# A change to a kernel

A Trainium2 kernel in raw Bass. Each change is traced through the code before it is run; then its result is given, and at the end why.

## The inputs

From the reference program:

~~~python
kernel_name = 'mk_decoder_postln_d1_seqx_r8_4bc967'
~~~

The reference program's inputs, by name, type and shape:

~~~text
x: float32 [32, 64, 512]
ctx_4096: float32 [32, 64, 512]
L0_xattn_Wq: float32 [512, 64]
L0_xattn_Wk: float32 [512, 64]
L0_xattn_Wv: float32 [512, 64]
L0_xattn_Wo: float32 [64, 512]
L0_xattn_bo: float32 [64]
L0_xattn_g: float32 [1, 64, 1]
L0_ffn_w_gate: float32 [1376, 512]
L0_ffn_w_up: float32 [1376, 512]
L0_ffn_w_down: float32 [512, 1376]
~~~

## The kernel

This version passes the check below. Parts that the changes do not touch are left out, as marked.

~~~python
import itertools
import math
from contextlib import ExitStack
import concourse.bass as bass
from concourse import mybir
from concourse.bass import ds
ALU = mybir.AluOpType
ACT = mybir.ActivationFunctionType
F32 = mybir.dt.float32
BF16 = mybir.dt.bfloat16
FP16 = mybir.dt.float16
FP8 = mybir.dt.float8e4
# ... lines 13 to 15 left out
P = 128
class Chain:
    def __init__(self, eng, sem):
        self.eng, self.sem, self.count = eng, sem, 0
# ... lines 20 to 25 left out
def decoder_kernel(nc, x, ctx_in, Wq, Wk, Wv, Wo, bo, g, w_gate, w_up, w_down, out):
    B, C, L = x.shape
# ... lines 28 to 30 left out
    FFN = w_gate.shape[0]
    GRP = 32
    T = B * C // P
    NJ = HID // P
    NT = L // P
    KT = L // P
    FT = (FFN + P - 1) // P
    FR = FFN - (FT - 1) * P
    GX, GH = L // GRP, FFN // GRP
    CH = [(0, 15 * GRP), (15 * GRP, 14 * GRP), (29 * GRP, 14 * GRP)]
    NC = len(CH)
    SCALE = float(DH) ** -0.5
    TINY = 2.0 ** math.floor(math.log2(1e-30))
    LG = L // 4
    CL = 16
    CHUNKS = LG // CL
    with ExitStack() as stack:
        def sb(name, shape, dt=F32):
            return stack.enter_context(nc.sbuf_tensor(name, shape, dt))
        def sem(name):
            return stack.enter_context(nc.semaphore(name))
        banks = stack.enter_context(nc.psum_tensor("banks", [P, 8, 512], F32))
        bank = [banks[:, i] for i in range(8)]
        ident = sb("ident", [P, P])
        ident_bf = sb("ident_bf", [P, P], BF16)
        wg_area = sb("wg_area", [P, KT * FFN // 2])
        wgT = wg_area[:].bitcast(BF16).rearrange("p (k f) -> p k f", k=KT)
        wuT = sb("wuT", [P, KT, FFN], BF16)
        wdT = sb("wdT", [P, FT, L], BF16)
# ... lines 60 to 99 left out
        both_x = big[:, 0:2 * T * L].rearrange("p (n l) -> p n l", n=B)
        x_pairs = big[:, 0:2 * T * L].rearrange("p (s t l) -> p t s l", s=2, t=T)
        x_by_batch = (x_pairs[0:C], x_pairs[C:P, :, ::-1])
        xt = cut(T * L).rearrange("p (t l) -> p t l", t=T)
        xsw = cut(T * L).rearrange("p (t l) -> p t l", t=T)
        xq = cut(C * LG).rearrange("p (c l) -> p c l", c=C)
        off = T * L
        EK = cut(4 * NJ * L).rearrange("p (s b j n) -> p s b j n", s=2, b=2, j=NJ)
# ... lines 108 to 125 left out
        PTs = cut(2 * NJ * L).rearrange("p (b j n) -> p b j n", b=2, j=NJ)
        aw_at = off
        Ysb = cut(L)
        Ysq = cut(L)
        xqb = cut(T * L // 2).bitcast(BF16).rearrange("p (t l) -> p t l", t=T)
        xy = cut(L)
        x8 = cut(L // 4).bitcast(FP8)
        xk = [cut(GX) for _ in range(3)]
        xqT = cut(L).bitcast(BF16).rearrange("p (s k t) -> p s k t", s=2, k=KT)
        aw_end = off
        wst = cut(2 * L).rearrange("p (s n) -> p s n", s=2)
        w8 = cut(L // 4).bitcast(FP8)
        wbf = cut(L // 2).bitcast(BF16)
# ... lines 139 to 141 left out
        ctxs = cut(2 * L).rearrange("p (s n) -> p s n", s=2)
# ... lines 143 to 162 left out
        off = T * L
# ... lines 164 to 166 left out
        assert off <= T * L + 4 * NJ * L
        off = T * L + 4 * NJ * L
        hq = cut(FFN).bitcast(BF16).rearrange("p (s n) -> p s n", s=2)
        hqT = cut(FT * P).bitcast(BF16).rearrange("p (s f t) -> p s f t", s=2, f=FT)
        yo = cut(2 * L).rearrange("p (s n) -> p s n", s=2)
        xo = cut(2 * L).rearrange("p (s n) -> p s n", s=2)
        assert off <= T * L + 4 * (NJ * L + NT * HID)
# ... lines 174 to 176 left out
        s.aw_scaled = sem("aw_scaled")
        s.aw_shifted = sem("aw_shifted")
        s.aw_clipped = sem("aw_clipped")
        s.aw_quantized = sem("aw_quantized")
        s.w_scaled = sem("w_scaled")
# ... lines 182 to 187 stand in the diff
        s.wo_copied = sem("wo_copied")
        s.b_ready = sem("b_ready")
        s.b_copied = sem("b_copied")
        s.g8_ready = sem("g8_ready")
        s.x_loaded = [sem(f"x_loaded_{piece}") for piece in range(4)]
# ... lines 193 to 207 left out
        s.ctx_loaded = [sem(f"ctx_loaded_{slot}") for slot in range(2)]
# ... lines 209 to 217 left out
        s.tr_ready = sem("tr_ready")
        s.tr_copied = sem("tr_copied")
# ... lines 220 to 232 left out
        s.x2_ready = sem("x2_ready")
        s.x1_var = sem("x1_var")
        s.x1_rstd = sem("x1_rstd")
        s.x2_var = sem("x2_var")
        s.x2_rstd = sem("x2_rstd")
# ... lines 238 to 243 stand in the diff
        s.h_inv_ready = sem("h_inv_ready")
        s.hy_ready = sem("hy_ready")
        s.h_clipped = sem("h_clipped")
        s.hq_ready = sem("hq_ready")
        s.down_part = sem("down_part")
        s.down_added = sem("down_added")
        s.out_ready = sem("out_ready")
        s.out_stored = [sem(f"out_stored_{slot}") for slot in range(2)]
        s.dve_chain = sem("dve_chain")
        s.pool_chain = sem("pool_chain")
        s.aw_loaded = [sem(f"aw_loaded_{slot}") for slot in range(3)]
        s.w_loaded = [sem(f"w_loaded_{slot}") for slot in range(2)]
# ... lines 256 to 258 left out
        DN = L // P
        AW = DN + 3
        WF = AW - DN
        ITEMS = 2 * (FT - WF)
        def aw_cols(a):
            return FFN if a < DN else 2 * L
        def item_rows(k):
            return P if k < ITEMS - 2 else FR
        def groups(a):
            return a.rearrange("p (g k) -> p g k", k=GRP)
        def spread(a, n):
# ... lines 270 to 312 stand in the diff
        tr_no = {}
        for t, group in first_groups:
            tr_no[t, group] = len(tr_no)
        for f in range(5, T - 3):
            for behind, group in slot_groups:
                if f - behind in tiles:
                    tr_no[f - behind, group] = len(tr_no)
        for t, group in middle_groups:
            tr_no[t, group] = len(tr_no)
        for u in range(7, 9):
            for behind, group in turn_groups:
                if u - behind in tiles:
                    tr_no[u - behind, group] = len(tr_no)
        for t, group in last_groups:
            tr_no[t, group] = len(tr_no)
        def aw_group(a):
            return (a, "d1") if a < DN else (a - DN, "gu")
        aw_last = tr_no[aw_group(AW - 1)]
        block = stack.enter_context(nc.Block())
        @block.sync
        def _(sp):
            def load_x(piece):
                sp.dma_start(xt[:, 4 * piece:4 * piece + 4], x_tok[:, 4 * piece:4 * piece + 4]).then_inc(s.x_loaded[piece], 16)
            def load_xq(j):
                sp.dma_start(xq[B * j:B * j + B], x[:, :, LG * j:LG * j + LG]).then_inc(s.xq_loaded, 16)
            def load_aw(a):
                if a >= 3:
                    sp.wait_ge(s.aw_clipped, a - 2)
                if a < DN:
                    sp.dma_start(awst[:, a % 3], w_down[P * a:P * a + P, :]).then_inc(s.aw_loaded[a % 3], 16)
                else:
                    r = P * (a - DN)
                    sp.dma_start(awst[:, a % 3, 0:L], w_gate[r:r + P, :]).then_inc(s.aw_loaded[a % 3], 16)
                    sp.dma_start(awst[:, a % 3, L:2 * L], w_up[r:r + P, :]).then_inc(s.aw_loaded[a % 3], 16)
            def load_ctx(t):
                if t >= 2:
                    sp.wait_ge(s.tr_ready, tr_no[t - 2, "ctx"] + 1)
                    sp.wait_ge(s.klog_ready, 8 * t - 8)
                sp.dma_start(ctxs[:, t % 2], ctx_tok[t]).then_inc(s.ctx_loaded[t % 2], 16)
            def load_item(k):
                if k >= 2:
# ... lines 354 to 359 stand in the diff
            for piece in range(4):
                load_x(piece)
            for h in range(2):
                sp.dma_start(wqn[:, :, C * h:C * h + C], Wq.rearrange("(t p) c -> p t c", p=P)).then_inc(s.small_loaded, 16)
            for h in range(2):
                sp.dma_start(wkn[:, :, C * h:C * h + C], Wk.rearrange("(t p) c -> p t c", p=P)).then_inc(s.small_loaded, 16)
            sp.dma_start(wvn, Wv.rearrange("(t p) c -> p t c", p=P)).then_inc(s.small_loaded, 16)
            sp.dma_start(won, Wo).then_inc(s.small_loaded, 16)
            for h in range(2):
                sp.dma_start(bo2[C * h:C * h + C, :], bo.rearrange("(c a) -> c a", a=1)).then_inc(s.small_loaded, 16)
                sp.dma_start(g8[C * h:C * h + C, :], g.rearrange("a c b -> (a c) b")).then_inc(s.small_loaded, 16)
# ... lines 371 to 374 left out
            for t in range(2):
                load_ctx(t)
            for a in range(DN, AW):
                load_aw(a)
            for t in range(2, T):
# ... lines 380 to 390 stand in the diff
        def _(pool):
            ch = Chain(pool, s.pool_chain)
            ch.link(pool.memset(ident[:], 0.0))
            ch.link(pool.affine_select(out=ident[:], in_=ident[:], compare_op=ALU.not_equal, fill=1.0, base=0,
                                       pattern=[[-1, P]], channel_multiplier=1))
            pool.tensor_copy(ident_bf[:], ident[:]).then_inc(s.consts, 1)
# ... lines 397 to 417 left out
            def dequant_aw(a):
                n = aw_cols(a)
                pool.wait_ge(s.aw_clipped, a + 1)
                if a >= 2:
                    pool.wait_ge(s.tr_ready, tr_no[aw_group(a - 2)] + 1)
                pool.tensor_tensor(groups(awbf[:, a % 2, 0:n]), groups(aw8[:, 0:n]),
                                  spread(aw_scale[:, a % 3, 0:n // GRP], n // GRP), ALU.mult).then_inc(s.aw_quantized, 1)
            def shift_item(k):
                n = item_rows(k)
# ... lines 427 to 773 left out
        def _(dve):
            ch = Chain(dve, s.dve_chain)
            def group_max(amax, src):
                ch.link(dve.tensor_reduce(amax, groups(src), X, ALU.max, apply_absolute_value=True))
# ... lines 778 to 792 left out
            def scale_item(k):
                n = item_rows(k)
                dve.wait_ge(s.w_loaded[k % 2], 16 * (k // 2) + 16)
                if k >= 2:
                    dve.wait_ge(s.w_quantized, k - 1)
                group_max(w_amax[0:n, k % 2], wst[0:n, k % 2]).then_inc(s.w_scaled, 1)
            def clip_item(k):
                n = item_rows(k)
                dve.wait_ge(s.w_shifted, k + 1)
                if k:
                    dve.wait_ge(s.w_quantized, k)
                to_fp8(w8[0:n], wst[0:n, k % 2]).then_inc(s.w_clipped, 1)
            def dequant_item(k):
# ... lines 806 to 812 stand in the diff
                dve.wait_ge(s.x_loaded[piece], 16)
                dve.tensor_copy(xsw[C:P, 4 * piece:4 * piece + 4], xt[0:C, 4 * piece:4 * piece + 4]
                                ).then_inc(s.swapped_down, 1)
            def shift_scores(c):
                dve.wait_ge(s.scores_ready, c + 1)
# ... lines 818 to 840 left out
            def ln_stats(src, st, mv, done):
                ch.link(dve.bn_stats(st[:], src))
# ... lines 843 to 850 left out
            def q_shift(f, i):
                if f >= 2 and i == 0:
                    dve.wait_ge(s.tr_ready, tr_no[f - 2, "p13"] + 1)
# ... lines 854 to 896 left out
            def scale_x(t):
                dve.wait_ge(s.x2_ready, t + 1)
                if t:
                    dve.wait_ge(s.xq_ready, t)
                group_max(xk[0], xt[:, t, :]).then_inc(s.x_scaled, 1)
            def quantize_x(t):
                dve.wait_ge(s.x_shifted, t + 1)
                ch.link(to_fp8(x8, xy))
                dve.tensor_tensor(groups(xqb[:, t]), groups(x8), spread(xk[2], GX), ALU.mult).then_inc(s.xq_ready, 1)
            def multiply_h(u, c):
                c0, w = CH[c]
                m = NC * u + c
# ... lines 909 to 911 left out
            def scale_hidden(u):
                dve.wait_ge(s.h_ready, NC * u + NC)
# ... lines 914 to 923 left out
            def dequant_hidden(u):
                dve.wait_ge(s.h_clipped, u + 1)
                if u >= 2:
                    dve.wait_ge(s.tr_ready, tr_no[u - 2, "h1"] + 1)
                else:
                    dve.wait_ge(s.tr_ready, tr_no[T - 1, "p13"] + 1)
# ... lines 930 to 1521 left out
        def _(act):
            def copy(dst, src):
                return act.activation(dst, src, ACT.Copy)
            def copy_project(w):
                act.wait_ge(s.proj_transposed, w + 1)
                copy((WqT, WkT)[w][:], bank[4 + w][:]).then_inc(s.proj_copied, 1)
            def copy_wo():
                act.wait_ge(s.wo_transposed, 1)
                copy(woT, bank[4][:, 0:NJ * C].rearrange("p (t c) -> p t c", t=NJ)).then_inc(s.wo_copied, 1)
            def copy_b():
                act.wait_ge(s.b_ready, 1)
                for h in range(2):
                    act.activation(Bs[:, :, C * h:C * h + C], bank[5 + h][:, 0:NJ * C].rearrange("p (j o) -> p j o", j=NJ),
                                   ACT.Copy, scale=SCALE).then_inc(s.b_copied, 1)
            def copy_down(a, r):
                n = tr_no[a, f"d{r}"]
                act.wait_ge(s.tr_ready, n + 1)
                src = bank[4 + n % 2].bitcast(BF16).rearrange("p (f o) -> p f o", o=P)
                o0 = slice(P * a, P * a + P)
                if r == 0:
                    copy(wdT[:, 0:8, o0], src).then_inc(s.tr_copied, 1)
                else:
                    copy(wdT[:, 8:FT - 1, o0], src[:, 0:FT - 9])
                    copy(wdT[0:FR, FT - 1, o0], src[0:FR, FT - 9]).then_inc(s.tr_copied, 1)
            def copy_gu(f):
                n = tr_no[f, "gu"]
                act.wait_ge(s.tr_ready, n + 1)
# ... lines 1549 to 1560 stand in the diff
            def spread_probs(c):
                act.wait_ge(s.pT_ready, c + 1)
                if c == 0:
                    act.wait_ge(s.consts, 4)
                if c >= 2:
# ... lines 1566 to 1574 left out
            def exp_k(f, i, par):
                if f >= 2 and i == 0:
                    act.wait_ge(s.tr_ready, tr_no[f - 2, f"k3{par}"] + 1)
# ... lines 1578 to 1584 left out
            def copy_ctx(t):
                n = tr_no[t, "ctx"]
                act.wait_ge(s.tr_ready, n + 1)
# ... lines 1588 to 1591 left out
                copy(ctxT, bank[4 + n % 2].rearrange("p (i c) -> p i c", i=NT)).then_inc(s.tr_copied, 1)
            def copy_k(t, i, par):
                n = tr_no[t, f"k{i}{par}"]
                act.wait_ge(s.tr_ready, n + 1)
# ... lines 1596 to 1599 left out
                copy(ET[:, par, i % 2], bank[4 + n % 2]).then_inc(s.tr_copied, 1)
            def copy_p(t, par, j):
                n = tr_no[t, f"p{par}{j}"]
                act.wait_ge(s.tr_ready, n + 1)
                if t and par == 0:
                    act.wait_ge(s.y_done, 4 * t - 3 + j)
                copy(PTs[:, par, j], bank[4 + n % 2]).then_inc(s.tr_copied, 1)
# ... lines 1607 to 1612 left out
            def copy_a(t):
# ... lines 1614 to 1616 left out
                copy(ATs, bank[6][:]).then_inc(s.at_copied, 1)
            def bias_y(t):
                act.wait_ge(s.y_done, 4 * t + 4)
                if t:
                    act.wait_ge(s.x2_added, t)
# ... lines 1622 to 1634 stand in the diff
                act.wait_ge(s.gu_ready, m + 1)
                if u >= 4:
                    act.wait_ge(s.h_clipped, u - 3)
                act.activation(hs[:, u % 4, c0:c0 + w], bank[2 * (m % 2)][:, 0:w], ACT.Silu).then_inc(s.silu_ready, 1)
            def copy_h(u, r):
                n = tr_no[u, f"h{r}"]
                act.wait_ge(s.tr_ready, n + 1)
                if u >= 2:
                    act.wait_ge(s.down_part, 2 * u + r - 3)
                src = bank[4 + n % 2].bitcast(BF16).rearrange("p (f n) -> p f n", n=P)
                if r == 0:
                    copy(hqT[:, u % 2, 0:6], src[:, 0:6]).then_inc(s.tr_copied, 1)
                else:
                    copy(hqT[:, u % 2, 6:FT - 1], src[:, 0:FT - 7])
                    copy(hqT[0:FR, u % 2, FT - 1], src[0:FR, FT - 7]).then_inc(s.tr_copied, 1)
# ... lines 1650 to 1690 left out
            exp_k(0, 3, 0)
            norm_x1(0)
            copy_down(2, 0)
            copy_ctx(0)
            exp_k(0, 3, 1)
# ... lines 1696 to 1702 stand in the diff
            exp_k(1, 0, 0)
            exp_k(1, 0, 1)
            copy_down(3, 1)
            norm_x1(1)
            copy_k(0, 1, 0)
# ... lines 1708 to 1743 left out
            copy_k(1, 1, 1)
            exp_k(2, 1, 1)
            exp_q(1, 3)
            bias_y(0)
            exp_k(2, 2, 0)
# ... lines 1749 to 1755 stand in the diff
            copy_k(1, 3, 1)
            copy_p(1, 0, 0)
            copy_p(1, 1, 0)
            exp_k(2, 3, 0)
            copy_a(1)
# ... lines 1761 to 1805 left out
            copy_p(2, 1, 3)
            exp_k(4, 0, 1)
            exp_q(3, 3)
            copy_k(3, 1, 0)
            bias_y(2)
# ... lines 1811 to 1817 stand in the diff
            copy_k(3, 3, 0)
            exp_q(4, 1)
            copy_k(3, 3, 1)
            exp_k(4, 2, 0)
            exp_k(4, 2, 1)
# ... lines 1823 to 1852 left out
            copy_k(4, 3, 1)
            norm_x2(2)
            exp_k(5, 2, 0)
            exp_k(5, 2, 1)
            copy_p(4, 0, 0)
# ... lines 1858 to 1864 stand in the diff
            exp_k(5, 3, 1)
            copy_p(4, 1, 1)
            copy_p(4, 0, 2)
            copy_k(5, 0, 0)
            norm_x1(6)
# ... lines 1870 to 1878 left out
            for f in range(5, T - 6):
# ... lines 1880 to 1886 left out
                exp_q(f + 1, 1)
                copy_k(f, 3, 1)
                exp_k(f + 1, 2, 0)
                exp_k(f + 1, 2, 1)
                copy_p(f, 0, 0)
# ... lines 1892 to 1898 stand in the diff
                exp_k(f + 1, 3, 1)
                norm_x2(f - 2)
                copy_p(f, 1, 1)
                copy_p(f, 0, 2)
                copy_k(f + 1, 0, 0)
# ... lines 1904 to 1921 left out
            copy_k(T - 6, 3, 1)
            exp_k(T - 5, 2, 0)
            exp_k(T - 5, 2, 1)
            copy_p(T - 6, 0, 0)
# ... lines 1926 to 1932 stand in the diff
            exp_k(T - 5, 3, 1)
            norm_x2(8)
            copy_p(T - 6, 1, 1)
            copy_p(T - 6, 0, 2)
# ... lines 1937 to 1956 left out
            copy_k(T - 5, 3, 1)
            exp_k(T - 4, 2, 0)
            exp_k(T - 4, 2, 1)
            copy_p(T - 5, 0, 0)
# ... lines 1961 to 1967 stand in the diff
            exp_k(T - 4, 3, 1)
            norm_x2(9)
            copy_p(T - 5, 1, 1)
            copy_p(T - 5, 0, 2)
# ... lines 1972 to 1991 left out
            copy_k(T - 4, 3, 0)
            copy_k(T - 4, 3, 1)
            exp_k(T - 3, 3, 0)
            copy_p(T - 4, 0, 0)
# ... lines 1996 to 2002 stand in the diff
            copy_p(T - 4, 1, 1)
            copy_p(T - 4, 0, 2)
            exp_q(T - 3, 2)
            exp_q(T - 3, 3)
# ... lines 2007 to 2022 left out
            exp_k(T - 2, 2, 0)
            copy_p(T - 3, 0, 0)
            norm_x1(T - 1)
            copy_k(T - 3, 3, 0)
# ... lines 2027 to 2033 stand in the diff
            exp_k(T - 2, 3, 0)
            exp_k(T - 2, 3, 1)
            copy_p(T - 3, 1, 1)
            copy_p(T - 3, 0, 2)
            copy_a(T - 3)
# ... lines 2039 to 2051 stand in the diff
            copy_k(T - 2, 2, 0)
            exp_q(T - 1, 0)
            exp_k(T - 1, 1, 0)
            exp_k(T - 1, 1, 1)
            bias_y(T - 3)
# ... lines 2057 to 2064 left out
            copy_p(T - 2, 1, 0)
            copy_ctx(T - 1)
            copy_p(T - 2, 0, 1)
            exp_q(T - 1, 2)
            copy_p(T - 2, 1, 1)
# ... lines 2070 to 2076 stand in the diff
            copy_p(T - 2, 1, 3)
            copy_k(T - 1, 0, 0)
# ... lines 2079 to 2092 stand in the diff
            copy_p(T - 1, 0, 1)
            silu(0, 0)
            copy_p(T - 1, 1, 1)
            copy_a(T - 1)
            copy_p(T - 1, 0, 2)
            silu(0, 1)
            copy_p(T - 1, 1, 2)
            silu(0, 2)
            copy_p(T - 1, 0, 3)
            copy_p(T - 1, 1, 3)
            bias_y(T - 1)
# ... lines 2104 to 2117 stand in the diff
            norm_x2(T - 1)
            copy_h(0, 1)
            silu(4, 0)
# ... lines 2121 to 2147 stand in the diff
                silu(u - 2, 2)
                silu(u - 1, 0)
# ... lines 2150 to 2161 stand in the diff
            silu(9, 2)
            silu(T - 6, 0)
            copy_h(7, 1)
# ... lines 2165 to 2173 stand in the diff
            result(6)
            silu(T - 5, 2)
            silu(T - 4, 0)
            copy_h(9, 0)
            silu(T - 4, 1)
# ... lines 2179 to 2195 stand in the diff
            silu(T - 1, 0)
            silu(T - 1, 1)
            copy_h(T - 5, 1)
            copy_h(T - 4, 0)
            silu(T - 1, 2)
# ... lines 2201 to 2214 left out
        def _(pe):
# ... lines 2216 to 2236 left out
            def transpose_down(a, r):
                n = tr_no[a, f"d{r}"]
                if r == 0:
                    pe.wait_ge(s.aw_quantized, a + 1)
                if n >= 2:
                    pe.wait_ge(s.tr_copied, n - 1)
                else:
                    pe.wait_ge(s.b_copied, 2)
                o = bank[4 + n % 2].bitcast(BF16)
                f0, f1 = ((0, 8), (8, FT))[r]
                for f in range(f0, f1):
                    m = P if f < FT - 1 else FR
                    last = pe.transpose(o[0:m, P * (f - f0):P * (f - f0) + P], awbf[:, a % 2, P * f:P * f + m], ident_bf[:])
                last.then_inc(s.tr_ready, 1)
            def transpose_gu(f):
                n = tr_no[f, "gu"]
                a = DN + f
                pe.wait_ge(s.aw_quantized, a + 1)
                pe.wait_ge(s.tr_copied, n - 1)
# ... lines 2256 to 2272 stand in the diff
                    pe.wait_ge(s.swapped_up, 4)
                    pe.wait_ge(s.swapped_down, 4)
                if c >= 2:
                    pe.wait_ge(s.scores_shifted, c - 1)
                for l in range(CL):
# ... lines 2278 to 2283 left out
            def messages(c, h):
# ... lines 2285 to 2288 left out
                if c == 1 and h == 0:
                    pe.wait_ge(s.b_copied, 2)
# ... lines 2291 to 2320 left out
            def transpose_ctx(t):
                n = tr_no[t, "ctx"]
                pe.wait_ge(s.ctx_loaded[t % 2], 16 * (t // 2) + 16)
                if n >= 2:
                    pe.wait_ge(s.tr_copied, n - 1)
                else:
                    pe.wait_ge(s.b_copied, 2)
                for i in range(NT):
                    last = pe.transpose(bank[4 + n % 2][:, P * i:P * i + P], ctxs[:, t % 2, P * i:P * i + P], ident[:])
                last.then_inc(s.tr_ready, 1)
            def transpose_k(t, i, par):
                n = tr_no[t, f"k{i}{par}"]
                if i == 0:
                    pe.wait_ge(s.k_exp_done, 8 * t + 7 + par)
                if n >= 2:
                    pe.wait_ge(s.tr_copied, n - 1)
                else:
                    pe.wait_ge(s.b_copied, 2)
# ... lines 2339 to 2341 left out
                last.then_inc(s.tr_ready, 1)
            def transpose_p(t, par, j):
                n = tr_no[t, f"p{par}{j}"]
                if j == 0:
                    pe.wait_ge(s.p_ready, 8 * t + 7 + par)
                pe.wait_ge(s.tr_copied, n - 1)
# ... lines 2348 to 2350 left out
                last.then_inc(s.tr_ready, 1)
            def a_product(t, i):
                if i == 0:
                    pe.wait_ge(s.tr_copied, tr_no[t, "ctx"] + 1)
# ... lines 2355 to 2358 left out
                pe.wait_ge(s.tr_copied, tr_no[t, f"k{i}1"] + 1)
# ... lines 2360 to 2377 left out
            def y_product(t, j):
                if j == 0:
                    pe.wait_ge(s.gt_copied, 2 * t + 2)
                pe.wait_ge(s.tr_copied, max(tr_no[t, f"p0{j}"], tr_no[t, f"p1{j}"]) + 1)
# ... lines 2382 to 2391 left out
            def spread_rn(t):
                pe.wait_ge(s.y_rn, t + 1)
                for i in range(NT):
                    for par in range(2):
                        last = pe.matmul(bank[7][C * par:C * par + C, P * i:P * i + P],
# ... lines 2397 to 2415 stand in the diff
                    pe.wait_ge(s.q_shifted, 4 * T)
                else:
                    pe.wait_ge(s.h_ready, m - 1)
                for o, wT in ((bank[2 * (m % 2)], wgT), (bank[2 * (m % 2) + 1], wuT)):
                    for f in range(KT):
                        last = pe.matmul(o[:, 0:w], xqT[:, u % 2, f], wT[:, f, c0:c0 + w],
                                         start=(f == 0), stop=(f == KT - 1))
                last.then_inc(s.gu_ready, 1)
            def transpose_h(u, r):
                n = tr_no[u, f"h{r}"]
                pe.wait_ge(s.hq_ready, u + 1)
                pe.wait_ge(s.tr_copied, n - 1)
                f0, f1 = ((0, 6), (6, FT))[r]
                o = bank[4 + n % 2].bitcast(BF16)
                for f in range(f0, f1):
                    m = P if f < FT - 1 else FR
                    last = pe.transpose(o[0:m, P * (f - f0):P * (f - f0) + P], hq[:, u % 2, P * f:P * f + m], ident_bf[:])
                last.then_inc(s.tr_ready, 1)
            def down(u, r):
                pe.wait_ge(s.tr_copied, tr_no[u, f"h{r}"] + 1)
# ... lines 2436 to 2482 left out
            k_logits(0, 3)
            transpose_down(2, 0)
            transpose_ctx(0)
            q_logits(0, 0)
            transpose_down(2, 1)
# ... lines 2488 to 2494 stand in the diff
            q_logits(0, 2)
            a_product(0, 0)
            transpose_k(0, 1, 0)
            k_logits(1, 1)
            q_logits(0, 3)
# ... lines 2500 to 2536 left out
            y_product(0, 2)
            y_product(0, 3)
            k_logits(2, 2)
            q_logits(2, 1)
            transpose_k(1, 2, 0)
# ... lines 2542 to 2548 stand in the diff
            transpose_k(1, 3, 1)
            k_logits(2, 3)
            transpose_p(1, 0, 0)
            transpose_p(1, 1, 0)
            a_product(1, 3)
# ... lines 2554 to 2605 left out
            transpose_k(3, 1, 0)
            y_product(2, 2)
            y_product(2, 3)
            transpose_k(3, 1, 1)
            k_logits(4, 1)
# ... lines 2611 to 2617 stand in the diff
            k_logits(4, 2)
            q_logits(4, 2)
            sum_squares(2)
            transpose_k(3, 3, 1)
            a_product(3, 2)
# ... lines 2623 to 2634 left out
            for f in range(5, T - 3):
# ... lines 2636 to 2654 left out
                k_logits(f, 2)
                q_logits(f, 2)
                transpose_k(f - 1, 3, 1)
                sum_squares(f - 2)
                a_product(f - 1, 2)
# ... lines 2660 to 2666 stand in the diff
                transpose_ctx(f)
                q_logits(f, 3)
                transpose_p(f - 1, 1, 1)
                transpose_p(f - 1, 0, 2)
                g_product(f - 1)
# ... lines 2672 to 2692 left out
            q_logits(T - 3, 2)
            k_logits(T - 3, 3)
            transpose_k(T - 4, 3, 1)
            sum_squares(T - 5)
            a_product(T - 4, 2)
# ... lines 2698 to 2704 stand in the diff
            q_logits(T - 3, 3)
            transpose_p(T - 4, 1, 1)
            transpose_p(T - 4, 0, 2)
            g_product(T - 4)
            transpose_k(T - 3, 0, 0)
# ... lines 2710 to 2727 left out
            k_logits(T - 2, 2)
            q_logits(T - 2, 2)
            transpose_p(T - 3, 0, 0)
            transpose_k(T - 3, 3, 0)
            sum_squares(T - 4)
# ... lines 2733 to 2739 stand in the diff
            a_product(T - 3, 3)
            transpose_p(T - 3, 1, 1)
            transpose_p(T - 3, 0, 2)
            spread_rn(T - 4)
            q_logits(T - 1, 0)
            transpose_p(T - 3, 1, 2)
# ... lines 2746 to 2759 stand in the diff
            transpose_p(T - 3, 1, 3)
            k_logits(T - 1, 1)
            transpose_k(T - 2, 2, 0)
            q_logits(T - 1, 1)
            transpose_k(T - 2, 2, 1)
# ... lines 2765 to 2773 left out
            transpose_p(T - 2, 1, 0)
            a_product(T - 2, 3)
            transpose_ctx(T - 1)
            transpose_p(T - 2, 0, 1)
            k_logits(T - 1, 3)
# ... lines 2779 to 2785 stand in the diff
            transpose_p(T - 2, 0, 3)
            y_product(T - 2, 0)
            transpose_p(T - 2, 1, 3)
            y_product(T - 2, 1)
            transpose_k(T - 1, 0, 0)
            transpose_k(T - 1, 0, 1)
            y_product(T - 2, 2)
# ... lines 2793 to 2799 stand in the diff
            y_product(T - 2, 3)
# ... lines 2801 to 2807 stand in the diff
            transpose_p(T - 1, 1, 0)
            transpose_p(T - 1, 0, 1)
            gate_up(0, 0)
            spread_rn(T - 2)
            transpose_p(T - 1, 1, 1)
# ... lines 2813 to 2816 left out
            gate_up(0, 2)
            transpose_p(T - 1, 0, 3)
            transpose_p(T - 1, 1, 3)
            y_product(T - 1, 0)
            y_product(T - 1, 1)
# ... lines 2822 to 2828 stand in the diff
            gate_up(2, 0)
# ... lines 2830 to 2837 stand in the diff
            transpose_h(0, 1)
            gate_up(3, 2)
            gate_up(4, 0)
            down(0, 0)
            down(0, 1)
# ... lines 2843 to 2849 stand in the diff
            gate_up(5, 0)
            transpose_h(2, 0)
# ... lines 2852 to 2858 stand in the diff
            down(3, 0)
# ... lines 2860 to 2866 stand in the diff
            gate_up(7, 0)
            for u in range(7, 9):
                transpose_h(u - 3, 1)
# ... lines 2870 to 2895 stand in the diff
            gate_up(T - 5, 2)
            down(8, 0)
            down(8, 1)
            transpose_h(9, 0)
# ... lines 2900 to 2910 stand in the diff
            gate_up(T - 3, 2)
# ... lines 2912 to 2918 stand in the diff
            down(T - 6, 0)
            down(T - 6, 1)
            gate_up(T - 1, 0)
            transpose_h(T - 4, 0)
# ... lines 2923 to 2957 left out
~~~

## The check

Each version is built for the chip and then run in the instruction-level simulator with its race detector on. The run must end, and the outputs must be finite and agree with the reference within bounds. A version can fail by a data race, a semaphore race, a deadlock, NaN or inf, wrong values, a read of memory that it has not written, or a refusal by the build. The simulator fills memory that was never written with NaN and refuses most reads of bytes that still belong to an earlier tile.

## Change 1, to the kernel above

~~~diff
--- before.py
+++ after.py
@@ -182,6 +182,7 @@
         s.w_shifted = sem("w_shifted")
         s.w_clipped = sem("w_clipped")
         s.w_quantized = sem("w_quantized")
+        s.w_transposed = sem("w_transposed")
         s.proj_transposed = sem("proj_transposed")
         s.proj_copied = sem("proj_copied")
         s.wo_transposed = sem("wo_transposed")
@@ -238,6 +239,7 @@
         s.x_scaled = sem("x_scaled")
         s.x_shifted = sem("x_shifted")
         s.xq_ready = sem("xq_ready")
+        s.x_transposed = [sem(f"x_transposed_{slot}") for slot in range(2)]
         s.gu_ready = sem("gu_ready")
         s.silu_ready = sem("silu_ready")
         s.h_ready = sem("h_ready")
@@ -270,43 +272,43 @@
             return a.unsqueeze(2).to_broadcast([a.shape[0], n, GRP])
         tiles = range(T)
         first_groups = (
-            (0, "d0"), (0, "d1"), (1, "d0"), (1, "d1"), (2, "d0"), (0, "ctx"), (2, "d1"), (0, "k00"), (0, "w"),
+            (0, "d0"), (0, "d1"), (1, "d0"), (1, "d1"), (2, "d0"), (0, "ctx"), (2, "d1"), (0, "k00"),
             (3, "d0"), (0, "k01"), (3, "d1"), (0, "k10"), (0, "k11"), (0, "k20"), (0, "k21"), (0, "k30"),
             (0, "k31"), (0, "gu"), (1, "gu"), (1, "ctx"), (1, "k00"), (1, "k01"), (0, "p00"), (0, "p10"),
             (0, "p01"), (1, "k10"), (0, "p11"), (0, "p02"), (0, "p12"), (0, "p03"), (2, "gu"), (0, "p13"),
-            (1, "k11"), (1, "k20"), (1, "k21"), (1, "w"), (1, "k30"), (1, "k31"), (1, "p00"), (1, "p10"),
+            (1, "k11"), (1, "k20"), (1, "k21"), (1, "k30"), (1, "k31"), (1, "p00"), (1, "p10"),
             (1, "p01"), (1, "p11"), (1, "p02"), (2, "k00"), (1, "p12"), (2, "k01"), (2, "ctx"), (1, "p03"),
             (1, "p13"), (2, "k10"), (2, "k11"), (2, "k20"), (2, "k21"), (2, "p00"), (2, "k30"), (2, "k31"),
             (2, "p10"), (2, "p01"), (3, "ctx"), (2, "p11"), (2, "p02"), (3, "k00"), (2, "p12"), (3, "k01"),
-            (2, "p03"), (2, "p13"), (3, "k10"), (3, "k11"), (3, "k20"), (2, "w"), (3, "k21"), (3, "k30"),
+            (2, "p03"), (2, "p13"), (3, "k10"), (3, "k11"), (3, "k20"), (3, "k21"), (3, "k30"),
             (3, "k31"), (3, "p00"), (3, "p10"), (3, "p01"), (4, "ctx"), (3, "p11"), (3, "p02"), (4, "k00"),
         )
         slot_groups = (
             (2, "p12"), (1, "k01"), (2, "p03"), (2, "p13"), (1, "k10"), (1, "k11"), (1, "k20"), (1, "k21"),
-            (1, "k30"), (1, "k31"), (1, "p00"), (1, "p10"), (2, "w"), (1, "p01"), (0, "ctx"), (1, "p11"),
+            (1, "k30"), (1, "k31"), (1, "p00"), (1, "p10"), (1, "p01"), (0, "ctx"), (1, "p11"),
             (1, "p02"), (0, "k00"),
         )
         middle_groups = (
             (T - 5, "p12"), (T - 4, "k01"), (T - 5, "p03"), (T - 5, "p13"), (T - 4, "k10"), (T - 4, "k11"),
             (T - 4, "k20"), (T - 4, "k21"), (T - 4, "k30"), (T - 4, "k31"), (T - 4, "p00"), (T - 4, "p10"),
-            (T - 5, "w"), (T - 4, "p01"), (T - 3, "ctx"), (T - 4, "p11"), (T - 4, "p02"), (T - 3, "k00"),
+            (T - 4, "p01"), (T - 3, "ctx"), (T - 4, "p11"), (T - 4, "p02"), (T - 3, "k00"),
             (T - 4, "p12"), (T - 3, "k01"), (T - 4, "p03"), (T - 4, "p13"), (T - 3, "k10"), (T - 3, "k11"),
             (T - 3, "k20"), (T - 3, "k21"), (T - 3, "p00"), (T - 3, "k30"), (T - 3, "p10"), (T - 3, "k31"),
-            (T - 4, "w"), (T - 3, "p01"), (T - 3, "p11"), (T - 3, "p02"), (T - 3, "p12"), (T - 2, "ctx"),
-            (T - 2, "k00"), (0, "x"), (T - 2, "k01"), (T - 2, "k10"), (T - 3, "p03"), (1, "x"), (T - 2, "k11"),
+            (T - 3, "p01"), (T - 3, "p11"), (T - 3, "p02"), (T - 3, "p12"), (T - 2, "ctx"),
+            (T - 2, "k00"), (T - 2, "k01"), (T - 2, "k10"), (T - 3, "p03"), (T - 2, "k11"),
             (T - 3, "p13"), (T - 2, "k20"), (T - 2, "k21"), (T - 2, "k30"), (T - 2, "p00"), (T - 2, "k31"),
-            (T - 2, "p10"), (T - 1, "ctx"), (T - 2, "p01"), (T - 2, "p11"), (T - 2, "p02"), (T - 3, "w"),
+            (T - 2, "p10"), (T - 1, "ctx"), (T - 2, "p01"), (T - 2, "p11"), (T - 2, "p02"),
             (T - 2, "p12"), (T - 2, "p03"), (T - 2, "p13"), (T - 1, "k00"), (T - 1, "k01"), (T - 1, "k10"),
-            (T - 1, "k11"), (T - 2, "w"), (T - 1, "k20"), (T - 1, "k21"), (T - 1, "k30"), (T - 1, "k31"),
-            (T - 1, "w"), (T - 1, "p00"), (T - 1, "p10"), (T - 1, "p01"), (T - 1, "p11"), (T - 1, "p02"),
-            (T - 1, "p12"), (T - 1, "p03"), (T - 1, "p13"), (2, "x"), (3, "x"), (4, "x"), (0, "h0"), (0, "h1"),
-            (1, "h0"), (1, "h1"), (5, "x"), (2, "h0"), (2, "h1"), (6, "x"), (3, "h0"), (3, "h1"), (7, "x"),
+            (T - 1, "k11"), (T - 1, "k20"), (T - 1, "k21"), (T - 1, "k30"), (T - 1, "k31"),
+            (T - 1, "p00"), (T - 1, "p10"), (T - 1, "p01"), (T - 1, "p11"), (T - 1, "p02"),
+            (T - 1, "p12"), (T - 1, "p03"), (T - 1, "p13"), (0, "h0"), (0, "h1"),
+            (1, "h0"), (1, "h1"), (2, "h0"), (2, "h1"), (3, "h0"), (3, "h1"),
             (4, "h0"),
         )
-        turn_groups = ((3, "h1"), (-1, "x"), (2, "h0"))
+        turn_groups = ((3, "h1"), (2, "h0"))
         last_groups = (
-            (6, "h1"), (T - 6, "x"), (7, "h0"), (7, "h1"), (T - 5, "x"), (8, "h0"), (T - 4, "x"), (8, "h1"),
-            (9, "h0"), (9, "h1"), (T - 3, "x"), (T - 2, "x"), (T - 6, "h0"), (T - 6, "h1"), (T - 1, "x"),
+            (6, "h1"), (7, "h0"), (7, "h1"), (8, "h0"), (8, "h1"),
+            (9, "h0"), (9, "h1"), (T - 6, "h0"), (T - 6, "h1"),
             (T - 5, "h0"), (T - 5, "h1"), (T - 4, "h0"), (T - 4, "h1"), (T - 3, "h0"), (T - 3, "h1"),
             (T - 2, "h0"), (T - 2, "h1"), (T - 1, "h0"), (T - 1, "h1"),
         )
@@ -354,6 +356,17 @@
                     sp.wait_ge(s.w_clipped, k - 1)
                 r, n = P * (WF + k // 2), item_rows(k)
                 sp.dma_start(wst[0:n, k % 2], (w_gate, w_up)[k % 2][r:r + n, :]).then_inc(s.w_loaded[k % 2], 16)
+            def transpose_item(k):
+                sp.wait_ge(s.w_quantized, k + 1)
+                if k == 0:
+                    sp.wait_ge(s.b_copied, 2)
+                r, m = P * (WF + k // 2), item_rows(k)
+                sp.dma_start_transpose((wgT, wuT)[k % 2][:, :, r:r + m], wbf[0:m]).then_inc(s.w_transposed, 16)
+            def transpose_x(u):
+                sp.wait_ge(s.xq_ready, u + 1)
+                if u >= 2:
+                    sp.wait_ge(s.gu_ready, NC * u - NC)
+                sp.dma_start_transpose(xqT[:, u % 2], xqb[:, u]).then_inc(s.x_transposed[u % 2], 16)
             load_aw(0)
             for k in range(2):
                 load_item(k)
@@ -380,11 +393,18 @@
                 if t < ITEMS:
                     load_item(t)
                 load_ctx(t)
-            for k in range(T, ITEMS):
-                load_item(k)
+                transpose_item(t - 2)
+            transpose_x(0)
+            transpose_x(1)
+            transpose_item(T - 2)
+            transpose_item(T - 1)
+            for u in range(2, 8):
+                transpose_x(u)
             for u in range(T):
                 sp.wait_ge(s.out_ready, u + 1)
                 sp.dma_start(out_tok[u], xo[:, u % 2]).then_inc(s.out_stored[u % 2], 16)
+                if u + 8 < T:
+                    transpose_x(u + 8)
             for slot in range(2):
                 sp.wait_ge(s.out_stored[slot], 8 * T)
         @block.gpsimd
@@ -806,7 +826,7 @@
                 n = item_rows(k)
                 dve.wait_ge(s.w_clipped, k + 1)
                 if k:
-                    dve.wait_ge(s.tr_ready, tr_no[k - 1, "w"] + 1)
+                    dve.wait_ge(s.w_transposed, 16 * k)
                 dve.tensor_tensor(groups(wbf[0:n]), groups(w8[0:n]), spread(w_scale[0:n, k % 2], GX), ALU.mult
                                   ).then_inc(s.w_quantized, 1)
             def swap_down(piece):
@@ -1549,12 +1569,6 @@
                 src = bank[4 + n % 2].bitcast(BF16).rearrange("p (w k r) -> p w k r", w=2, k=KT)
                 copy(wgT[:, :, P * f:P * f + P], src[:, 0])
                 copy(wuT[:, :, P * f:P * f + P], src[:, 1]).then_inc(s.tr_copied, 1)
-            def copy_item(k):
-                n = tr_no[k, "w"]
-                act.wait_ge(s.tr_ready, n + 1)
-                r, m = P * (WF + k // 2), item_rows(k)
-                src = bank[4 + n % 2].bitcast(BF16)[:, 0:KT * P].rearrange("p (k r) -> p k r", k=KT)
-                copy((wgT, wuT)[k % 2][:, :, r:r + m], src[:, :, 0:m]).then_inc(s.tr_copied, 1)
             def swap_up(piece):
                 act.wait_ge(s.x_loaded[piece], 16)
                 copy(xsw[0:C, 4 * piece:4 * piece + 4], xt[C:P, 4 * piece:4 * piece + 4]).then_inc(s.swapped_up, 1)
@@ -1622,13 +1636,6 @@
                 else:
                     act.wait_ge(s.tr_ready, aw_last + 1)
                 act.activation(Ysb, bank[7][:], ACT.Identity, bias=bo2[:, 0:1]).then_inc(s.y_biased, 1)
-            def copy_xT(u):
-                n = tr_no[u, "x"]
-                act.wait_ge(s.tr_ready, n + 1)
-                if u >= 2:
-                    act.wait_ge(s.gu_ready, NC * u - NC)
-                copy(xqT[:, u % 2], bank[4 + n % 2].bitcast(BF16)[:, 0:L].rearrange("p (k n) -> p k n", k=KT)
-                     ).then_inc(s.tr_copied, 1)
             def silu(u, c):
                 c0, w = CH[c]
                 m = NC * u + c
@@ -1696,7 +1703,6 @@
             copy_down(2, 1)
             exp_q(0, 0)
             copy_k(0, 0, 0)
-            copy_item(0)
             copy_down(3, 0)
             copy_k(0, 0, 1)
             exp_q(0, 1)
@@ -1749,7 +1755,6 @@
             copy_k(1, 2, 0)
             copy_k(1, 2, 1)
             exp_q(2, 0)
-            copy_item(1)
             exp_k(2, 2, 1)
             copy_k(1, 3, 0)
             exp_q(2, 1)
@@ -1811,7 +1816,6 @@
             copy_k(3, 1, 1)
             copy_k(3, 2, 0)
             exp_k(4, 1, 0)
-            copy_item(2)
             exp_k(4, 1, 1)
             exp_q(4, 0)
             copy_k(3, 2, 1)
@@ -1858,7 +1862,6 @@
             copy_p(4, 1, 0)
             exp_q(5, 2)
             copy_a(4)
-            copy_item(3)
             copy_p(4, 0, 1)
             exp_k(5, 3, 0)
             copy_ctx(5)
@@ -1892,7 +1895,6 @@
                 copy_p(f, 1, 0)
                 exp_q(f + 1, 2)
                 copy_a(f)
-                copy_item(f - 1)
                 copy_p(f, 0, 1)
                 exp_k(f + 1, 3, 0)
                 copy_ctx(f + 1)
@@ -1926,7 +1928,6 @@
             copy_p(T - 6, 1, 0)
             exp_q(T - 5, 2)
             copy_a(T - 6)
-            copy_item(9)
             copy_p(T - 6, 0, 1)
             exp_k(T - 5, 3, 0)
             copy_ctx(T - 5)
@@ -1961,7 +1962,6 @@
             copy_p(T - 5, 1, 0)
             exp_q(T - 4, 2)
             copy_a(T - 5)
-            copy_item(T - 6)
             copy_p(T - 5, 0, 1)
             exp_k(T - 4, 3, 0)
             copy_ctx(T - 4)
@@ -1996,7 +1996,6 @@
             copy_p(T - 4, 1, 0)
             exp_k(T - 3, 3, 1)
             copy_a(T - 4)
-            copy_item(T - 5)
             copy_p(T - 4, 0, 1)
             copy_ctx(T - 3)
             norm_x2(T - 6)
@@ -2027,7 +2026,6 @@
             copy_p(T - 3, 1, 0)
             exp_k(T - 2, 2, 1)
             copy_k(T - 3, 3, 1)
-            copy_item(T - 4)
             copy_p(T - 3, 0, 1)
             exp_q(T - 2, 2)
             norm_x2(T - 5)
@@ -2039,13 +2037,11 @@
             copy_p(T - 3, 1, 2)
             copy_ctx(T - 2)
             copy_k(T - 2, 0, 0)
-            copy_xT(0)
             copy_k(T - 2, 0, 1)
             exp_q(T - 2, 3)
             copy_k(T - 2, 1, 0)
             copy_p(T - 3, 0, 3)
             exp_k(T - 1, 0, 0)
-            copy_xT(1)
             exp_k(T - 1, 0, 1)
             copy_k(T - 2, 1, 1)
             copy_p(T - 3, 1, 3)
@@ -2070,7 +2066,6 @@
             copy_a(T - 2)
             copy_p(T - 2, 0, 2)
             exp_k(T - 1, 3, 0)
-            copy_item(T - 3)
             copy_p(T - 2, 1, 2)
             copy_p(T - 2, 0, 3)
             exp_k(T - 1, 3, 1)
@@ -2079,14 +2074,12 @@
             copy_k(T - 1, 0, 1)
             copy_k(T - 1, 1, 0)
             copy_k(T - 1, 1, 1)
-            copy_item(T - 2)
             exp_q(T - 1, 3)
             copy_k(T - 1, 2, 0)
             copy_k(T - 1, 2, 1)
             bias_y(T - 2)
             copy_k(T - 1, 3, 0)
             copy_k(T - 1, 3, 1)
-            copy_item(T - 1)
             copy_p(T - 1, 0, 0)
             norm_x2(T - 3)
             copy_p(T - 1, 1, 0)
@@ -2104,14 +2097,11 @@
             silu(1, 0)
             norm_x2(T - 2)
             silu(1, 1)
-            copy_xT(2)
             silu(1, 2)
             silu(2, 0)
             silu(2, 1)
             silu(2, 2)
-            copy_xT(3)
             silu(3, 0)
-            copy_xT(4)
             silu(3, 1)
             copy_h(0, 0)
             silu(3, 2)
@@ -2121,27 +2111,23 @@
             copy_h(1, 0)
             copy_h(1, 1)
             silu(4, 1)
-            copy_xT(5)
             silu(4, 2)
             copy_h(2, 0)
             copy_h(2, 1)
             silu(5, 0)
             silu(5, 1)
-            copy_xT(6)
             copy_h(3, 0)
             silu(5, 2)
             silu(6, 0)
             copy_h(3, 1)
             result(0)
             silu(6, 1)
-            copy_xT(7)
             silu(6, 2)
             silu(7, 0)
             copy_h(4, 0)
             result(1)
             copy_h(4, 1)
             silu(7, 1)
-            copy_xT(8)
             result(2)
             for u in range(9, T - 6):
                 copy_h(u - 4, 0)
@@ -2150,12 +2136,10 @@
                 copy_h(u - 4, 1)
                 result(u - 6)
                 silu(u - 1, 1)
-                copy_xT(u)
             copy_h(6, 0)
             silu(8, 2)
             silu(9, 0)
             copy_h(6, 1)
-            copy_xT(T - 6)
             silu(9, 1)
             result(4)
             copy_h(7, 0)
@@ -2165,9 +2149,7 @@
             result(5)
             silu(T - 6, 1)
             silu(T - 6, 2)
-            copy_xT(T - 5)
             copy_h(8, 0)
-            copy_xT(T - 4)
             silu(T - 5, 0)
             copy_h(8, 1)
             silu(T - 5, 1)
@@ -2179,17 +2161,14 @@
             copy_h(9, 1)
             result(7)
             silu(T - 4, 2)
-            copy_xT(T - 3)
             result(8)
             silu(T - 3, 0)
             silu(T - 3, 1)
-            copy_xT(T - 2)
             silu(T - 3, 2)
             silu(T - 2, 0)
             copy_h(T - 6, 0)
             copy_h(T - 6, 1)
             result(9)
-            copy_xT(T - 1)
             silu(T - 2, 1)
             silu(T - 2, 2)
             copy_h(T - 5, 0)
@@ -2256,17 +2235,6 @@
                 o = bank[4 + n % 2].bitcast(BF16)
                 for k in range(2 * KT):
                     last = pe.transpose(o[:, P * k:P * k + P], awbf[:, a % 2, P * k:P * k + P], ident_bf[:])
-                last.then_inc(s.tr_ready, 1)
-            def transpose_item(k):
-                n, m = tr_no[k, "w"], item_rows(k)
-                pe.wait_ge(s.w_quantized, k + 1)
-                if n >= 2:
-                    pe.wait_ge(s.tr_copied, n - 1)
-                else:
-                    pe.wait_ge(s.b_copied, 2)
-                o = bank[4 + n % 2].bitcast(BF16)
-                for q in range(KT):
-                    last = pe.transpose(o[:, P * q:P * q + m], wbf[0:m, P * q:P * q + P], ident_bf[0:m, 0:m])
                 last.then_inc(s.tr_ready, 1)
             def scores(c):
                 if c == 0:
@@ -2397,19 +2365,14 @@
                                          yrn[:, i, par:par + 1].to_broadcast([P, C]), ident[:],
                                          start=True, stop=True)
                 last.then_inc(s.rn_spread, 1)
-            def transpose_x(u):
-                n = tr_no[u, "x"]
-                pe.wait_ge(s.xq_ready, u + 1)
-                pe.wait_ge(s.tr_copied, n - 1)
-                o = bank[4 + n % 2].bitcast(BF16)
-                for k in range(KT):
-                    last = pe.transpose(o[:, P * k:P * k + P], xqb[:, u, P * k:P * k + P], ident_bf[:])
-                last.then_inc(s.tr_ready, 1)
             def gate_up(u, c):
                 c0, w = CH[c]
                 m = NC * u + c
                 if c == 0:
-                    pe.wait_ge(s.tr_copied, max(tr_no[u, "x"], tr_no[ITEMS - 1, "w"]) + 1)
+                    pe.wait_ge(s.x_transposed[u % 2], 16 * (u // 2) + 16)
+                    if u == 0:
+                        pe.wait_ge(s.w_transposed, 16 * ITEMS)
+                        pe.wait_ge(s.tr_copied, tr_no[aw_group(AW - 1)] + 1)
                 if m == 0:
                     pe.wait_ge(s.k_exp_done, 8 * T)
                 elif m == 1:
@@ -2488,7 +2451,6 @@
             k_logits(1, 0)
             transpose_k(0, 0, 0)
             q_logits(0, 1)
-            transpose_item(0)
             transpose_down(3, 0)
             transpose_k(0, 0, 1)
             transpose_down(3, 1)
@@ -2542,7 +2504,6 @@
             transpose_k(1, 2, 1)
             sum_squares(0)
             a_product(1, 1)
-            transpose_item(1)
             transpose_k(1, 3, 0)
             a_product(1, 2)
             q_logits(2, 2)
@@ -2611,7 +2572,6 @@
             a_product(3, 0)
             transpose_k(3, 2, 0)
             q_logits(4, 1)
-            transpose_item(2)
             transpose_k(3, 2, 1)
             a_product(3, 1)
             transpose_k(3, 3, 0)
@@ -2660,7 +2620,6 @@
                 transpose_p(f - 1, 0, 0)
                 transpose_p(f - 1, 1, 0)
                 a_product(f - 1, 3)
-                transpose_item(f - 2)
                 k_logits(f, 3)
                 transpose_p(f - 1, 0, 1)
                 spread_rn(f - 2)
@@ -2698,7 +2657,6 @@
             transpose_p(T - 4, 0, 0)
             transpose_p(T - 4, 1, 0)
             a_product(T - 4, 3)
-            transpose_item(T - 5)
             transpose_p(T - 4, 0, 1)
             spread_rn(T - 5)
             transpose_ctx(T - 3)
@@ -2733,7 +2691,6 @@
             transpose_p(T - 3, 1, 0)
             a_product(T - 3, 2)
             transpose_k(T - 3, 3, 1)
-            transpose_item(T - 4)
             q_logits(T - 2, 3)
             transpose_p(T - 3, 0, 1)
             k_logits(T - 2, 3)
@@ -2746,14 +2703,12 @@
             transpose_ctx(T - 2)
             g_product(T - 3)
             transpose_k(T - 2, 0, 0)
-            transpose_x(0)
             k_logits(T - 1, 0)
             transpose_k(T - 2, 0, 1)
             transpose_k(T - 2, 1, 0)
             y_product(T - 3, 0)
             transpose_p(T - 3, 0, 3)
             a_product(T - 2, 0)
-            transpose_x(1)
             y_product(T - 3, 1)
             transpose_k(T - 2, 1, 1)
             y_product(T - 3, 2)
@@ -2779,7 +2734,6 @@
             transpose_p(T - 2, 1, 1)
             spread_rn(T - 3)
             transpose_p(T - 2, 0, 2)
-            transpose_item(T - 3)
             g_product(T - 2)
             q_logits(T - 1, 3)
             transpose_p(T - 2, 1, 2)
@@ -2793,7 +2747,6 @@
             transpose_k(T - 1, 1, 0)
             transpose_k(T - 1, 1, 1)
             a_product(T - 1, 0)
-            transpose_item(T - 2)
             transpose_k(T - 1, 2, 0)
             a_product(T - 1, 1)
             transpose_k(T - 1, 2, 1)
@@ -2801,7 +2754,6 @@
             transpose_k(T - 1, 3, 0)
             transpose_k(T - 1, 3, 1)
             a_product(T - 1, 2)
-            transpose_item(T - 1)
             sum_squares(T - 2)
             transpose_p(T - 1, 0, 0)
             a_product(T - 1, 3)
@@ -2822,7 +2774,6 @@
             y_product(T - 1, 2)
             y_product(T - 1, 3)
             gate_up(1, 0)
-            transpose_x(2)
             gate_up(1, 1)
             sum_squares(T - 1)
             gate_up(1, 2)
@@ -2830,8 +2781,6 @@
             spread_rn(T - 1)
             gate_up(2, 1)
             gate_up(2, 2)
-            transpose_x(3)
-            transpose_x(4)
             gate_up(3, 0)
             gate_up(3, 1)
             transpose_h(0, 0)
@@ -2843,7 +2792,6 @@
             transpose_h(1, 0)
             transpose_h(1, 1)
             gate_up(4, 1)
-            transpose_x(5)
             gate_up(4, 2)
             down(1, 0)
             down(1, 1)
@@ -2852,7 +2800,6 @@
             transpose_h(2, 1)
             gate_up(5, 1)
             down(2, 0)
-            transpose_x(6)
             down(2, 1)
             transpose_h(3, 0)
             gate_up(5, 2)
@@ -2860,7 +2807,6 @@
             transpose_h(3, 1)
             gate_up(6, 0)
             gate_up(6, 1)
-            transpose_x(7)
             down(3, 1)
             gate_up(6, 2)
             transpose_h(4, 0)
@@ -2870,26 +2816,22 @@
                 gate_up(u, 1)
                 down(u - 3, 0)
                 down(u - 3, 1)
-                transpose_x(u + 1)
                 transpose_h(u - 2, 0)
                 gate_up(u, 2)
                 gate_up(u + 1, 0)
             transpose_h(6, 1)
             gate_up(9, 1)
             down(6, 0)
-            transpose_x(T - 6)
             down(6, 1)
             transpose_h(7, 0)
             gate_up(9, 2)
             gate_up(T - 6, 0)
             transpose_h(7, 1)
             gate_up(T - 6, 1)
-            transpose_x(T - 5)
             down(7, 0)
             gate_up(T - 6, 2)
             down(7, 1)
             transpose_h(8, 0)
-            transpose_x(T - 4)
             gate_up(T - 5, 0)
             transpose_h(8, 1)
             gate_up(T - 5, 1)
@@ -2900,11 +2842,9 @@
             gate_up(T - 4, 0)
             gate_up(T - 4, 1)
             transpose_h(9, 1)
-            transpose_x(T - 3)
             gate_up(T - 4, 2)
             down(9, 0)
             down(9, 1)
-            transpose_x(T - 2)
             gate_up(T - 3, 0)
             gate_up(T - 3, 1)
             transpose_h(T - 6, 0)
@@ -2912,7 +2852,6 @@
             gate_up(T - 2, 0)
             transpose_h(T - 6, 1)
             gate_up(T - 2, 1)
-            transpose_x(T - 1)
             gate_up(T - 2, 2)
             transpose_h(T - 5, 0)
             transpose_h(T - 5, 1)
~~~

### Trace

1. Hunks in diff order.
- New semaphores: `w_transposed`, and `x_transposed[0..1]`.
- The group tables lose every "w" and "x" entry, so `tr_no` is renumbered along with the bank parity `4 + n % 2`.
- SP gains `transpose_item` (reads `wbf`, writes `wgT`/`wuT`) and `transpose_x` (reads `xqb`, writes `xqT`). Its load loop and output loop change.
- DVE `dequant_item` waits on `w_transposed` in place of `tr_ready`.
- ACT loses `copy_item` and `copy_xT`, with all their calls.
- PE loses `transpose_item` and `transpose_x`. `gate_up` gets new waits.

2. Sizes. One bank holds 512 fp32 and the slices of x in fours over four pieces give T = 16. L = 512 and KT = NT = 4. CH ends at 43*32, so FFN = 1376, FT = 11 and FR = 96. Then DN = 4, AW = 7, WF = 3 and ITEMS = 2*(11-3) = 16 = T. The removed loop `for k in range(T, ITEMS)` was empty, so no load is lost.

3. Are the new DMAs legal? They come from SP. The Trainium skill's page on DMA requires HWDGE, an SBUF destination, 2-byte data, partitions in multiples of 16 and 32-byte alignment. Sources are bf16 with 128 or 96 partitions, both multiples of 16. In `wgT`, r is a multiple of 128 elements (256 bytes), and the k step is 2752 bytes = 86*32. In `xqT`, the slots and k steps are multiples of 256 bytes. The base offsets are partly in left-out lines. Destination [128, 4, m] against source [m, 512] has equal element counts: row r, column 128k+p goes to [p, k, r], as the removed per-128 transposes and copy did. The Trainium skill does not say how the call folds 512 columns into k, so some doubt stays here.

4. Can two transposing streams corrupt each other? That page warns about different streams. Every printed transposing DMA is issued on SP, so there is one stream, and ordinary loads beside it need nothing.

5. `wbf` and `w_transposed`. Item 0: SP waits `w_quantized` 1. `dequant_item(1)` waits `w_transposed` 16, `dequant_item(7)` waits 112, `dequant_item(15)` waits 240. `transpose_item(k+1)` needs `w_quantized` k+2, which needs DMA k finished. At most one is in flight, so each multiple of 16 names one DMA. The final count is 256, which is what `gate_up(0,0)` waits for.

6. `xqT` and `x_transposed`. `transpose_x(u)` for u >= 2 waits `gu_ready` 3u-3. The last product of tile u-2 is m = 3(u-2)+2 = 3u-4, whose increment brings the count to 3u-3, so readers are finished. Before that, `gate_up(u-2, 0)` had waited for the slot's previous full increment. Slot sums: u=0 waits 16, u=2 waits 32, u=15 waits 128. No two DMAs share one semaphore in flight. The source `xqb[:, u]` is separate per tile and is covered by `xq_ready` u+1.

7. Are the `wgT`/`wuT` reads covered? Before, one `tr_copied` wait covered items and all "gu" copies. Now 256 covers the items, and `tr_no[aw_group(6)] + 1` = (2,"gu") covers the ACT copies, ACT being in order. The three column blocks 0..383 come from gu, and 384..1375 from items. Complete.

8. Could item 0 overwrite an older use of `wg_area`? Lines 60 to 99 are left out. SP reaches item 0 after `load_ctx(2)`, which needs `tr_ready` past (0,"ctx") and `klog_ready` 8, and then waits `w_quantized` 1 and `b_copied` 2. That covers the weight products and the PE prefix up to `transpose_ctx(0)`. No printed line shows a later reader.

9. Renumbering. Each removed table entry has a removed PE call and a removed ACT call at matching places: (0,"w") between k00 and d0 of 3, and the loop's (2,"w") with `copy_item(f - 1)` and PE `transpose_item(f - 2)`. The remaining groups keep their relative order. Waits such as `tr_copied, n - 1` then still mean that group n-2 left the bank. For n < 2, `b_copied` 2 still guards; those are (0,"d0") and (0,"d1"), and `transpose_down` has that branch. `transpose_gu` has n far above 2.

10. `gate_up` bank waits. m=0 writes banks 0 and 1 after `k_exp_done` 128; m=1 waits `q_shifted` 64; later ones wait `h_ready` m-1. These are kept. Did the removed `tr_copied` wait on item 15 protect anything else? The silu writes over the EK area follow `gu_ready` 1, and PE transposes of (T-1) k groups precede `gate_up(0, 0)` in PE order. The PE prefix is unchanged apart from removed transposes.

11. Deadlock in the load loop. SP now blocks on `transpose_item(t-2)` before `load_ctx(t+1)`. Item k holds back ctx k+3. PE formerly transposed item k before any `k_logits(k+3, ...)`: item 0 beside q_logits(0,1), item 2 beside k_logits(4,2), loop item f-2 before k_logits(f,3). Those PE calls waited for the same `w_quantized`, so dequant k did not need ctx k+3. In the other direction, DMA k needs ctx k transposed and `klog_ready` 8k+8, both earlier in PE than its old transpose k. `load_item(k+2)` needs only `w_clipped` k+1. No cycle.

12. The end of loads. Order is item 13, x(0), x(1), item 14, item 15. `dequant_item(15)` now needs x(1) issued, hence `xq_ready` 2. Formerly dequant 14 waited for PE's item 13, which stood after PE `transpose_x(1)`, so quantize_x(1) precedes it on DVE. This closes too.

13. The output loop. x(2) to x(7) need at most `gu_ready` 18, tile 5 done; out 0 waits behind them. x(8) follows `out_ready` 1: ACT `result(0)` stands after `copy_h(3, 1)`, whose PE transpose precedes `gate_up(6, 0)`, well before gate_up(8,0). x(9) needs result(1), which precedes `copy_h(4, 1)`; gate_up(9,0) closes the u=8 turn. x(11) needs result(3), after `copy_h(5, 1)`, whose transpose is in turn u=8. x(12) needs result(4), before `copy_h(7, 0)`. x(15) needs result(7), after `copy_h(9, 1)`, whose transpose follows gate_up(12,1) and precedes gate_up(15,0). x(13) and x(14) need result(5) and result(6), before silu(10,1) and silu(11,2). No circular wait shows. `out_stored` still reaches 8*16 = 128.

14. Weighing. No printed line yields a race, a miscount or a cycle. The riskiest new access is the DMA write into `xqT`, closed by `sp.wait_ge(s.gu_ready, NC * u - NC)` and the slot semaphore wait in `gate_up`. What remains is the builder's reading of the three-dimensional transpose destination and the unseen contents of `wg_area`. The forecast is a pass.

Verdict before the run: it passes the check (chance of passing: 77 in 100).

### Result

The version passed the check. It also gave the right result on a Trainium2 chip.

## Why change 1 passed

A near version failed with a semaphore race:

~~~text
SemaphoreRace: SP (I-200) increments semaphore 171:x_transposed from 48 to 64 and is not ordered after PE (I-9178)'s wait for it >= 48, which can be met by SP (I-197) (incremented it to 48) and also by this update: on hardware the wait may pass after either.
~~~

From that version to this one:

~~~diff
--- before.py
+++ after.py
@@ -240,5 +240,5 @@
         s.x_shifted = sem("x_shifted")
         s.xq_ready = sem("xq_ready")
-        s.x_transposed = sem("x_transposed")
+        s.x_transposed = [sem(f"x_transposed_{slot}") for slot in range(2)]
         s.gu_ready = sem("gu_ready")
         s.silu_ready = sem("silu_ready")
@@ -367,5 +367,5 @@
                 if u >= 2:
                     sp.wait_ge(s.gu_ready, NC * u - NC)
-                sp.dma_start_transpose(xqT[:, u % 2], xqb[:, u]).then_inc(s.x_transposed, 16)
+                sp.dma_start_transpose(xqT[:, u % 2], xqb[:, u]).then_inc(s.x_transposed[u % 2], 16)
             load_aw(0)
             for k in range(2):
@@ -2370,5 +2370,5 @@
                 m = NC * u + c
                 if c == 0:
-                    pe.wait_ge(s.x_transposed, 16 * u + 16)
+                    pe.wait_ge(s.x_transposed[u % 2], 16 * (u // 2) + 16)
                     if u == 0:
                         pe.wait_ge(s.w_transposed, 16 * ITEMS)
~~~

The easiest place to break was the completion count that lets PE read `xqT`. SP may issue `transpose_x(u)` once `gu_ready` reaches 3u-3, so tiles u-1 and u can both be transposing while PE still waits for tile u-1.

The near version counted both on one semaphore. `transpose_x(3)` needs only `gu_ready` 6, which tiles 0 and 1 give. Nothing orders it after the wait for 48 in `gate_up(2, 0)`, nor after the completion of `transpose_x(2)`, which that wait counts. The message says that the increment from 48 to 64 is not ordered after that wait and can also meet it. The Trainium skill's DMA page gives the hardware reason. The 16 parts of a DMA finish independently, so a later DMA's early parts can fill an earlier one's count.

Here `.then_inc(s.x_transposed[u % 2], 16)` and `16 * (u // 2) + 16` pair each wait with its own slot. The next DMA on that slot is tile u+2, held by `sp.wait_ge(s.gu_ready, NC * u - NC)` until `gu_ready` is 3u+3. That value follows `gate_up(u, 2)`, hence follows the wait in `gate_up(u, 0)`. So no later increment can meet it.

`w_transposed` can stay single: `dequant_item(k)` waits 16k before it lets DMA k be issued, so one is in flight.

The trace in hindsight. The forecast was right. Step 6 decided it: the slot counts 16, 32 and 128 recount correctly, and "No two DMAs share one semaphore in flight" is the property that the near version lacked. Step 5 closed the same question for `w_transposed`.

Step 3's doubt about the three-dimensional transpose destination is settled by the right result in the simulator and on the chip. Steps 8 and 10 leaned on left-out lines, for the contents of `wg_area` and for what the silu writes cover; the simulator run reported no race there. Step 13 skipped x(10); it needs `result(2)`, which stands before the u = 9 turn, and the run ended without deadlock.

To carry over. When transposes move from PE to DMA with two buffers, check for each completion wait that the next DMA incrementing the same semaphore is issued only after that wait has passed or after the DMAs that the wait counts have completed; if two slots can be in flight and are waited for separately, each needs its own semaphore.
